# A change to a kernel

A Trainium2 kernel in raw Bass. Each change is traced through the code before it is run; then its result is given, and at the end why.

## The inputs

The reference program's inputs, by name, type and shape:

~~~text
x: float32 [12500, 64]
src: int32 [200000]
dst: int32 [200000]
edge_attr_32: float32 [200000, 32]
edge_weight: float32 [200000]
edge_weight_n2: float32 [200000]
L0_gnn_Wf1: float32 [160, 64]
L0_gnn_bf1: float32 [64]
L0_gnn_Ws1: float32 [160, 64]
L0_gnn_bs1: float32 [64]
L0_gnn_gw1: float32 [64]
L0_gnn_gb1: float32 [64]
L0_gnn_gm1: float32 [64]
L0_gnn_Wf2: float32 [160, 64]
L0_gnn_bf2: float32 [64]
L0_gnn_Ws2: float32 [160, 64]
L0_gnn_bs2: float32 [64]
L0_gnn_gw2: float32 [64]
L0_gnn_gb2: float32 [64]
L0_gnn_gm2: float32 [64]
L1_gnn_W: float32 [64, 64]
L1_gnn_b: float32 [64]
L1_gnn_deg_coeff: float32 [2]
L1_gnn_coeff_param: float32 [3]
L1_gnn_scale_param: float32 [1]
~~~

## The kernel

This version passes the check below. Parts that the changes do not touch are left out, as marked.

~~~python
from contextlib import ExitStack
import numpy as np
import concourse.bass as bass
from concourse import mybir
P = 128
N, E, D, DA = 12500, 200000, 64, 32
TILES = 4
COLS = TILES * P
NT = -(-N // P)
NP = NT * P
GROUPS = 2 * (-(-E // (4 * COLS)))
PAIRS = GROUPS // 2
HALF = GROUPS * COLS
EP = 2 * HALF
SLOTS = 2 * TILES
CH = 7
CHUNKS = NT // CH
CP = CHUNKS // 2
CW = CH * D
SEARCH = 448
SC_COLS = 5
S_COLS = 100
SEARCHES = S_COLS // (2 * SC_COLS)
ACCS = 4
RUNS = SLOTS // ACCS
AROWS = NP + P
PADS_FROM = (N - (P - 1) * NT) * D
ZW = AROWS // P * D // 2
ZI = 49 * D
CLEARS = 2 * ACCS + 1 + EP // P * D // ZI
GATE_MIN = -44.0
EPS = 1e-5
SIM_EPS = 1e-8
SLOPE = 0.01
assert NT % (2 * CH) == 0 and SEARCH * SEARCH == EP and NT + 1 <= S_COLS and N > (P - 1) * NT
ALU = mybir.AluOpType
ACT = mybir.ActivationFunctionType
AX = mybir.AxisListType
F32 = mybir.dt.float32
I32 = mybir.dt.int32
BF16 = mybir.dt.bfloat16
ds = bass.ds
class Steps:
    def __init__(self, engine, sem):
        self.engine, self.sem, self.total, self.k, self.at = engine, sem, 0, 0, 0
    def begin(self, trip=0, per=0):
        self.at, self.k = self.total + trip * per, 0
    def end(self, trips=1, per=None):
        assert per is None or per == self.k, (per, self.k)
        self.total += trips * self.k
        self.at, self.k = self.total, 0
    def then(self, instruction):
        self.k += 1
        instruction.then_inc(self.sem, 1)
        self.engine.wait_ge(self.sem, self.at + self.k)
def gnn(nc, x, dst_rows, dst_blocks, dst_prev, block_last, seam_dst, src_g, src_e, dst_e, adj_e, deg_e,
        attr_t, conv, W, b, deg_coeff, coeff_param, scale_param, out):
    with ExitStack() as ctx:
        def sb(name, shape, dt=F32):
            return ctx.enter_context(nc.sbuf_tensor(name, shape, dt))
        def psum(name, shape):
            return ctx.enter_context(nc.psum_tensor(name, shape, F32))
        def sem(name):
            return ctx.enter_context(nc.semaphore(name))
        def two(name):
            return [sem(f"{name}_{i}") for i in range(2)]
        def dram(name, shape, dt=F32):
            return nc.dram_tensor(name, shape, dt).ap()
        inj_d = dram("first_edge_rows", [EP + P, D])
        sums_d = dram("running_sums", [EP + 1, D])
# ... lines 71 to 75 left out
        sums_groups = sums_d[0:EP].rearrange("(g p r) f -> g p (r f)", p=P, r=SLOTS)
        same_groups = same_d.rearrange("(g c) -> g c", c=COLS)
        ident = sb("ident", [P, P])
        ones = sb("ones", [P, P])
        before = sb("before", [P, P])
        zeros = sb("zeros", [P, ZW])
        node_id_i = sb("node_id_i", [P, S_COLS], I32)
        node_id = sb("node_id", [P, S_COLS])
        drop_i = sb("drop_i", [P, 2], I32)
        drop = sb("drop", [P, 2])
        w_dst = sb("w_dst", [P, 2, 2, P])
        w_src = sb("w_src", [P, 2, 2, P])
        w_attr = sb("w_attr", [2 * DA + 1, 2, 2, P])
        norm_w = sb("norm_w", [P, 2, 3, D])
# ... lines 90 to 93 left out
        first_idx = sb("first_idx", [P, NT])
# ... lines 95 to 97 left out
        H = sb("H", [P, NT * D])
        X = sb("X", [P, NT * D])
        put_nodes = sb("put_nodes", [P, 2, CH], I32)
        get_nodes = sb("get_nodes", [P, 2, CH], I32)
        stage = sb("stage", [P, 2, CW])
# ... lines 103 to 116 left out
        G = sb("G", [P, 2, SLOTS * D])
        xd_t = sb("xd_t", [P, 2, COLS])
        arena = sb("arena", [P, 17600])
        def carve():
            at = [0]
            def tile(*shape, dt=F32):
                n = int(np.prod(shape))
                view = arena[:, at[0]:at[0] + n]
                at[0] += n
                if dt != F32:
                    view = view.bitcast(dt)
                names = "abc"[:len(shape)]
                sizes = dict(zip(names[1:], shape[1:]))
                return view.rearrange(f"p ({' '.join(names)}) -> p {' '.join(names)}", **sizes) if len(shape) > 1 else view
            return tile
        tile = carve()
        dst_now, dst_was, src_i, dst_i = (tile(GROUPS * SLOTS, dt=I32) for _ in range(4))
        deg, deg_tmp = tile(GROUPS * SLOTS), tile(GROUPS * SLOTS)
        last_i, last_f, junk = tile(SEARCH, dt=I32), tile(SEARCH), tile(SEARCH)
        block_rows = tile(2, SC_COLS, SEARCH, dt=I32)
        search = tile(2, 3, SC_COLS)
        block_of, first, valid = tile(S_COLS), tile(S_COLS), tile(NT)
        same_all = sb("same_all", [P, EP // P], BF16)
        block_idx = sb("block_idx", [P, 2, SC_COLS], I32)
        tile = carve()
        squares = tile(NT * D)
        xs_t = tile(2, COLS)
        gv = tile(2, 2, COLS)
        soft, msg = tile(COLS), tile(COLS)
        sum_t = tile(2, COLS)
# ... lines 147 to 163 left out
        s_nodes = sem("x_loaded")
        s_search = sem("search_inputs_loaded")
        s_edges = sem("edge_scalars_loaded")
        s_weights = sem("weights_loaded")
        s_zeros = sem("zeros_set")
        s_tiles = sem("weight_tiles_zeroed")
        s_pool = sem("pool_constants")
        s_cleared = sem("tables_cleared")
        s_same_set = sem("same_set")
        s_same = sem("same_stored")
        s_dve = sem("dve_steps")
        s_act = sem("act_steps")
        s_ptick = sem("pool_waited")
        s_atick = sem("act_waited")
        s_petick = sem("pe_waited")
        s_bidx = sem("block_idx_ready")
        s_rows = two("block_rows_gathered")
        s_deg = sem("deg_ready")
        s_dega = sem("deg_activated")
        s_setup = sem("setup_done")
        s_pnodes = sem("put_nodes_ready")
        s_stage = sem("stage_ready")
        s_scat = sem("node_columns_scattered")
        s_table = two("chunk_stored")
# ... lines 188 to 245 left out
        by_sp = [s_table, s_out_st, s_stored]
        def done(rnd, h, buf, back=0):
            return h * 2 + (rnd * GROUPS + buf + 3 - back)
        def cdone(rnd, h, buf, back=0):
            return h * 2 + (rnd * CHUNKS + buf + 3 - back)
        def scattered(rnd, h, buf, column=CH):
            return h * (32 * CH) + 16 * (rnd * NT + buf * CH + column)
        def tabled(rnd, h, back=0):
            return h * 16 + 16 * (rnd * CP + 2 - back)
        def stored(rnd, h, back=0):
            return h * 16 + 16 * (rnd * PAIRS + 2 - back)
        def loaded(layer, h):
            return h * 48 + 48 * (layer * PAIRS + 1)
        def loaded_one(amount, layer, h):
            return h * amount + amount * (layer * PAIRS + 1)
        def gathered(layer, h):
            return h * (16 * SLOTS) + 16 * SLOTS * (layer * PAIRS + 1)
        def added(h, buf, run):
            return h * (16 * SLOTS) + 16 * (buf * SLOTS + run * ACCS) // 2
        def put_before(engine, h, buf):
            for half in range(2):
                if not at_start(h):
                    engine.wait_ge(s_added[half], added(h, buf, 0) - 8 * SLOTS)
        def at_start(h):
            return isinstance(h, int) and h == 0
        def all_trips(engine, body, trips):
            body(0)
            with engine.Fori(1, trips) as i:
                body(i)
        def chunk(h, buf):
            return ds(h * (2 * CW) + buf * CW, CW)
        def ccols(h, buf):
            return ds(h * (2 * CH) + buf * CH, CH)
        def nodes(ap):
            return ap.rearrange("(p t) f -> p (t f)", p=P)
        def by_node(ap):
            return ap.rearrange("p (c f) -> p c f", f=D)
        def across(ap, n):
            return ap.unsqueeze(1).to_broadcast([P, n, ap.shape[1]])
        def along(ap, n):
            return ap.unsqueeze(2).to_broadcast([P, ap.shape[1], n])
        def turned(ap, j):
            return ap.rearrange("p (q j) -> p q j", j=TILES)[:, :, j]
        def pipeline(engine, *stages, steps=None, per=0):
            def step(i, buf):
                for stage_, lag in stages:
                    h = i + (buf - lag) // 2
                    if not isinstance(h, int) or 0 <= h < PAIRS:
                        stage_(h, (buf - lag) % 2)
            lags = [lag for _, lag in stages]
            head, tail = max(1, -(-max(lags) // 2)), PAIRS - -(min(lags) // 2)
            if steps:
                steps.begin()
            for k in range(2 * head):
                step(k // 2, k % 2)
            if steps:
                steps.end()
            with engine.Fori(head, tail) as i:
                if steps:
                    steps.begin(i - head, per)
                step(i, 0)
                step(i, 1)
            if steps:
                steps.end(tail - head, per)
                steps.begin()
            for k in range(2 * tail, GROUPS + max(lags)):
                step(k // 2, k % 2)
            if steps:
                steps.end()
        block = ctx.enter_context(nc.Block())
        @block.sync
        def _(sp):
            def load(out_, in_, s):
                sp.dma_start(out_, in_).then_inc(s, 16)
# ... lines 320 to 348 left out
            for layer in range(3):
                sp.wait_ge(s_scat, 16 * NT * (layer + 1))
                sp.wait_ge(s_sget, 16 * (layer + 1))
                load(inj_d[1:2, :], seam_get[0:1, :], s_sput)
                sp.wait_ge(s_sput, 16 * (layer + 1))
                def load_idx(h, buf):
                    if not at_start(h):
                        if layer < 2:
                            sp.wait_ge(s_gath[buf], gathered(layer, h - 1))
                        else:
                            sp.wait_ge(s_used, done(0, h, buf, 2))
                    load(idx[:, buf], src_g[:, ds((h * 2 + buf) * SLOTS, SLOTS)], s_idx[buf])
                def load_group(h, buf):
                    g = h * 2 + buf
                    sp.wait_ge(s_scan, done(layer, h, buf, 2))
                    load(inj[:, buf], inj_groups[ds(g, 1)].rearrange("a p c -> p (a c)"), s_load[buf])
                    load_same(same, s_load, g, buf)
                    if layer < 2:
                        sp.wait_ge(s_gates, done(layer, h, buf, 2))
                        load(attr[0:2 * DA, buf], attr_t[ds(g, 1)].rearrange("a k c -> k (a c)"), s_attr[buf])
                def load_same(tile_, s, g, buf):
                    for half in range(2):
                        load(tile_[half * D:(half + 1) * D, buf],
                             same_groups[ds(g + half * GROUPS, 1), :].to_broadcast([D, COLS]), s[buf])
                def load_again(h, buf):
                    sp.wait_ge(s_sumt, done(layer, h, buf, 2))
                    load_same(same_sum, s_same_sum, h * 2 + buf, buf)
                def store_sums(h, buf):
                    g = h * 2 + buf
                    sp.wait_ge(s_sums, done(layer, h, buf))
                    load(sums_groups[ds(g, 1)].rearrange("a p c -> p (a c)"), sums[:, buf], s_stored[buf])
# ... lines 380 to 387 left out
                for buf in range(2):
                    sp.wait_ge(s_stored[buf], stored(layer, PAIRS - 1))
                load(seam_row[:], sums_d[EP - 2:EP - 1, :].to_broadcast([P, D]), s_seam)
                table_out = nodes((h_d, wh_d)[layer])
                with sp.Fori(0, CP) as i:
                    for buf in range(2):
                        sp.wait_ge(s_stage, cdone(layer + 1, i, buf))
                        load(table_out[:, chunk(i, buf)], stage[:, buf], s_table[buf])
                if layer == 0:
                    sp.wait_ge(s_hcopy, cdone(0, CP - 1, 1))
                    load(H[P - 1:P, PADS_FROM:NT * D], zeros[0:1, 0:NT * D - PADS_FROM], s_pads)
            for half in range(2):
                sp.wait_ge(s_added[half], 8 * GROUPS * SLOTS)
            with sp.Fori(0, CP) as i:
                for buf in range(2):
                    sp.wait_ge(s_fused, cdone(0, i, buf, 2))
                    for a in range(ACCS):
                        load(fin[:, buf, a], nodes(acc_d[a][0:NP])[:, chunk(i, buf)], s_fin[buf])
                for buf in range(2):
                    sp.wait_ge(s_result, cdone(0, i, buf))
                    load(nodes(out)[:, chunk(i, buf)], z[:, buf], s_out_st[buf])
            for buf in range(2):
                sp.wait_ge(s_out_st[buf], 16 * (CP + 1))
        @block.gpsimd
        def _(pool):
            pool.memset(ident[:], 0.0).then_inc(s_pool, 1)
            pool.memset(before[:], 1.0).then_inc(s_pool, 1)
            pool.wait_ge(s_pool, 2)
            pool.affine_select(out=ident[:], in_=ident[:], compare_op=ALU.not_equal, fill=1.0, base=0,
                               pattern=[[-1, P]], channel_multiplier=1).then_inc(s_pool, 1)
            pool.affine_select(out=before[:], in_=before[:], compare_op=ALU.is_gt, fill=0.0, base=0,
                               pattern=[[-1, P]], channel_multiplier=1).then_inc(s_pool, 1)
            pool.iota(node_id_i[:], pattern=[[1, S_COLS]], base=0, channel_multiplier=NT).then_inc(s_pool, 1)
            pool.iota(drop_i[:, 0:1], pattern=[[1, 1]], base=EP, channel_multiplier=1).then_inc(s_pool, 1)
            pool.iota(drop_i[:, 1:2], pattern=[[1, 1]], base=NP, channel_multiplier=1).then_inc(s_pool, 1)
            def wait(s, value):
                pool.wait_ge(s, value)
                pool.sem_inc(s_ptick, 1)
            def gather(out_, table_in, index, s):
                pool.indirect_dma_start(out_, None, table_in, bass.IndirectOffsetOnAxis(ap=index, axis=0)).then_inc(s, 16)
            with pool.Fori(0, SEARCHES) as i:
                for buf in range(2):
                    wait(s_bidx, cdone(0, i, buf))
                    for c in range(SC_COLS):
                        gather(block_rows[:, buf, c], dst_blocks, block_idx[:, buf, c:c + 1], s_rows[buf])
            for layer in range(3):
                if layer == 0:
                    pool.wait_ge(s_cleared, 16 * CLEARS)
                def put_rows(h):
                    for buf in range(2):
                        wait(s_pnodes, cdone(layer, h, buf))
                        wait(s_stage, cdone(layer, h, buf))
                        for c in range(CH):
                            if layer or buf or c or not at_start(h):
                                wait(s_scat, scattered(layer, h, buf, c))
                            pool.indirect_dma_start(
                                inj_d, bass.IndirectOffsetOnAxis(ap=put_nodes[:, buf, c:c + 1], axis=0),
                                stage[:, buf, c * D:(c + 1) * D], None).then_inc(s_scat, 16)
                all_trips(pool, put_rows, CP)
                table_in = (x, h_d, wh_d)[layer]
                if layer:
                    for buf in range(2):
                        pool.wait_ge(s_table[buf], tabled(layer - 1, CP - 1))
                else:
                    pool.wait_ge(s_edges, 16 * 8)
                if layer:
                    pool.wait_ge(s_sput, 16 * layer)
                gather(seam_get[:], table_in, seam_idx[:], s_sget)
                def gather_group(h, buf, first=0, to=SLOTS):
                    if first == 0:
                        wait(s_idx[buf], h * 16 + 16 * (layer * PAIRS + 1))
                        if layer < 2:
                            wait(s_gt, done(layer, h, buf, 2))
                        else:
                            wait(s_used, done(0, h, buf, 2))
                    for k in range(first, to):
                        gather(G[:, buf, k * D:(k + 1) * D], table_in, idx[:, buf, k:k + 1], s_gath[buf])
                def add_run(h, buf, run):
                    if run == 0:
                        wait(s_pidx, done(0, h, buf))
                        wait(s_put, done(0, h, buf))
                    for a in range(ACCS):
                        half = a // (ACCS // 2)
                        if a % (ACCS // 2) == 0 and (run or buf or not at_start(h)):
                            wait(s_added[half], added(h, buf, run))
                        k = run * ACCS + a
                        pool.indirect_dma_start(
                            acc_d[a], bass.IndirectOffsetOnAxis(ap=put_idx[:, buf, k:k + 1], axis=0),
                            put[:, buf, k * D:(k + 1) * D], None, compute_op=ALU.add).then_inc(s_added[half], 16)
                if layer == 2:
                    split = SLOTS - ACCS // 2
                    pipeline(pool, (lambda h, buf: gather_group(h, buf, 0, split), 0),
                             (lambda h, buf: add_run(h, buf, 0), 2),
                             (lambda h, buf: gather_group(h, buf, split, SLOTS), 0),
                             (lambda h, buf: add_run(h, buf, 1), 2))
                    break
                with pool.Fori(0, PAIRS) as i:
                    for buf in range(2):
                        gather_group(i, buf)
                for buf in range(2):
                    pool.wait_ge(s_stored[buf], stored(layer, PAIRS - 1))
                with pool.Fori(0, CP) as i:
                    for buf in range(2):
                        wait(s_gnodes, cdone(layer, i, buf))
                        for c in range(CH):
                            gather(agg[:, buf, c * D:(c + 1) * D], sums_d, get_nodes[:, buf, c:c + 1], s_agg[buf])
        @block.tensor
        def _(pe):
            pe.wait_ge(s_pool, 7)
            pe.wait_ge(s_weights, 16 * (2 * 19 + 2))
            def turn_inj(layer, h, buf):
                pe.wait_ge(s_load[buf], loaded(layer, h))
                pe.wait_ge(s_scan, done(layer, h, buf, 1))
                for j in range(TILES):
                    mm = pe.transpose(turned(ps_inj, j), inj[:, buf, j * P:(j + 1) * P], ident[:])
                mm.then_inc(s_injt, 1)
            for layer in range(2):
                def turn_rows(h, buf):
                    turn_inj(layer, h, buf)
                    pe.wait_ge(s_gath[buf], gathered(layer, h))
                    pe.wait_ge(s_xs, done(layer, h, buf, 1))
                    for j in range(TILES):
                        mm = pe.transpose(turned(ps_g, j), G[:, buf, j * P:(j + 1) * P], ident[:])
                    mm.then_inc(s_gt, 1)
# ... lines 512 to 523 left out
                def turn_sums(h, buf):
                    pe.wait_ge(s_sumt, done(layer, h, buf))
                    pe.wait_ge(s_sums, done(layer, h, buf, 1))
                    for j in range(TILES):
                        mm = pe.transpose(ps_out[:, j * P:(j + 1) * P], turned(sum_t[:, buf], j), ident[:])
                    mm.then_inc(s_turned, 1)
# ... lines 530 to 534 left out
            with pe.Fori(0, CP) as i:
                for buf in range(2):
                    pe.wait_ge(s_z, cdone(0, i, buf))
                    pe.wait_ge(s_ztc, cdone(0, i, buf, 1))
                    pe.sem_inc(s_petick, 1)
                    for c in range(CH):
                        mm = pe.transpose(ps_gv[0:D, 0, c // TILES, c % TILES * P:(c % TILES + 1) * P],
                                          z[:, buf, c * D:(c + 1) * D], ident[:])
                    mm.then_inc(s_zt, 1)
                    pe.wait_ge(s_ztc, cdone(0, i, buf))
                    pe.wait_ge(s_whc, cdone(0, i, buf, 1))
                    for c in range(CH):
                        mm = pe.matmul(ps_out[:, c * D:(c + 1) * D], x2_t[:, buf, c * P:(c + 1) * P], w_lin[:],
# ... lines 548 to 550 left out
            def turn_src_dst(h, buf):
                turn_inj(2, h, buf)
                pe.wait_ge(s_srcf, done(0, h, buf))
                pe.wait_ge(s_equal, done(0, h, buf, 2))
                for k in range(SLOTS):
                    mm = pe.transpose(spread[:, buf, k], src_f[:, buf, k:k + 1].to_broadcast([P, P]), ident[:])
                mm.then_inc(s_srcb, 1)
                pe.wait_ge(s_scan, done(2, h, buf))
                pe.wait_ge(s_sq, done(0, h, buf, 1))
                for j in range(TILES):
                    mm = pe.transpose(ps_g[:, j * P:(j + 1) * P], turned(xd_t[:, buf], j), ident[:])
                mm.then_inc(s_wt, 1)
            def combine(h, buf):
                pe.wait_ge(s_equal, done(0, h, buf))
                pe.wait_ge(s_wm, done(0, h, buf))
                pe.wait_ge(s_put, done(0, h, buf, 1))
                for k in range(SLOTS):
                    mm = pe.matmul(ps_out[:, k * D:(k + 1) * D], equal[:, buf, k * P:(k + 1) * P],
                                   w_msg[:, buf, k * D:(k + 1) * D], start=True, stop=True)
                mm.then_inc(s_comb, 1)
            pipeline(pe, (turn_src_dst, 0), (combine, 1))
        @block.scalar
        def _(act):
            steps = Steps(act, s_act)
            act.wait_ge(s_zeros, 1)
            for a in range(ACCS):
                rows_a = acc_d[a].rearrange("(p r) f -> p (r f)", p=P)
                for k in range(2):
                    act.dma_start(rows_a[:, k * ZW:(k + 1) * ZW], zeros[:]).then_inc(s_cleared, 16)
            act.dma_start(sums_d[EP:EP + 1, :], zeros[0:1, 0:D]).then_inc(s_cleared, 16)
            inj_rows = inj_d[0:EP].rearrange("(p r) f -> p (r f)", p=P)
            with act.Fori(0, EP // P * D // ZI) as i:
                act.dma_start(inj_rows[:, ds(i * ZI, ZI)], zeros[:, 0:ZI]).then_inc(s_cleared, 16)
            def wait(s, value):
                act.wait_ge(s, value)
                act.sem_inc(s_atick, 1)
            act.wait_ge(s_deg, 1)
            steps.begin()
            steps.then(nc.scalar.activation(deg_tmp, deg_tmp, ACT.Exp))
# ... lines 590 to 594 left out
            for layer in range(2):
                def copy_rows(h, buf):
                    act.wait_ge(s_gt, done(layer, h, buf))
                    act.wait_ge(s_gates, done(layer, h, buf, 2))
                    nc.scalar.copy(xs_t[:, buf], ps_g[:]).then_inc(s_xs, 1)
                def gates(h, buf):
                    act.wait_ge(s_gates, done(layer, h, buf))
                    act.wait_ge(s_msg, done(layer, h, buf, 2))
                    steps.then(nc.scalar.activation(gv[:, buf, 1], ps_gv[:, buf, 1], ACT.Abs))
                    act.wait_ge(s_fold, done(layer, h, buf))
                    both = gv[:, buf].rearrange("p k c -> p (k c)")
                    steps.then(nc.scalar.activation(both, both, ACT.Exp, scale=-1.0))
                    steps.then(nc.scalar.activation(both, both, ACT.Ln, bias=1.0))
                    nc.scalar.activation(both[:, 0:COLS], both[:, 0:COLS], ACT.Exp, scale=-1.0).then_inc(s_lns, 1)
                def copy_sums(h, buf):
                    act.wait_ge(s_turned, done(layer, h, buf))
                    act.wait_ge(s_stored[buf], stored(layer, h, 1))
                    nc.scalar.copy(sums[:, buf], ps_out[:]).then_inc(s_sums, 1)
# ... lines 613 to 616 left out
                if layer == 0:
                    with act.Fori(0, CP) as i:
                        for buf in range(2):
                            wait(s_stage, cdone(1, i, buf))
                            nc.scalar.copy(H[:, chunk(i, buf)], stage[:, buf]).then_inc(s_hcopy, 1)
                    continue
                with act.Fori(0, CP) as i:
                    for buf in range(2):
                        act.wait_ge(s_lnv, cdone(0, i, buf))
                        nc.scalar.activation(small[:, buf, 2], small[:, buf, 2], ACT.Sqrt).then_inc(s_lnr, 1)
                        wait(s_z, cdone(0, i, buf))
                        nc.scalar.copy(H[:, chunk(i, buf)], z[:, buf]).then_inc(s_hcopy, 1)
                        act.wait_ge(s_zt, cdone(0, i, buf))
                        act.wait_ge(s_wh, cdone(0, i, buf, 2))
                        for k, n in ((0, TILES * P), (1, (CH - TILES) * P)):
                            c = nc.scalar.copy(x2_t[0:D, buf, k * COLS:k * COLS + n], ps_gv[0:D, 0, k, 0:n])
                        c.then_inc(s_ztc, 1)
                        act.wait_ge(s_wh, cdone(0, i, buf))
                        act.wait_ge(s_scat, scattered(2, i, buf - 2))
                        act.wait_ge(s_table[buf], tabled(1, i, 1))
                        nc.scalar.copy(stage[:, buf], ps_out[:, 0:CW]).then_inc(s_stage, 1)
                        nc.scalar.copy(X[:, chunk(i, buf)], ps_out[:, 0:CW]).then_inc(s_whc, 1)
            def dst_rows(h, buf):
                act.wait_ge(s_wt, done(0, h, buf))
                act.wait_ge(s_wm, done(0, h, buf, 2))
                nc.scalar.copy(wc[:, buf], ps_g[:]).then_inc(s_wc, 1)
                act.wait_ge(s_n2, done(0, h, buf, 1))
                nc.scalar.activation(sq[:, 0:SLOTS * D], ps_g[:], ACT.Square)
            def copy_put(h, buf):
                act.wait_ge(s_comb, done(0, h, buf))
                put_before(act, h, buf)
                nc.scalar.copy(put[:, buf], ps_out[:]).then_inc(s_put, 1)
            def src_squares(h, buf):
                act.wait_ge(s_gath[buf], gathered(2, h))
                nc.scalar.activation(sq[:, SLOTS * D:], G[:, buf], ACT.Square).then_inc(s_sq, 1)
                act.wait_ge(s_n2, done(0, h, buf))
                nc.scalar.activation(dots[:, 3], dots[:, 3], ACT.Sqrt).then_inc(s_nn, 1)
            pipeline(act, (dst_rows, 0), (copy_put, 1), (src_squares, 0))
            with act.Fori(0, CP) as i:
                for buf in range(2):
                    act.wait_ge(s_lnv, cdone(1, i, buf))
                    nc.scalar.activation(small[:, buf, 2], small[:, buf, 2], ACT.Sqrt).then_inc(s_lnr, 1)
        @block.vector
        def _(dve):
            v = nc.vector
            steps = Steps(dve, s_dve)
            then = steps.then
            v.memset(zeros[:], 0.0).then_inc(s_zeros, 1)
            for s in by_two:
                dve.sem_inc(s, 2)
# ... lines 667 to 678 left out
            v.tensor_tensor(same_all[:], dst_now, dst_was, ALU.is_equal).then_inc(s_same_set, 1)
            then(v.tensor_copy(last_f, last_i))
            dve.wait_ge(s_pool, 7)
            then(v.tensor_copy(node_id[:], node_id_i[:]))
            then(v.tensor_copy(drop[:], drop_i[:]))
            steps.end()
            def find_block(h, buf):
                at = ds(h * (2 * SC_COLS) + buf * SC_COLS, SC_COLS)
                then(v.tensor_scalar(search[:, buf, 0], node_id[:, at], 0.0, None, ALU.add))
                for c in range(SC_COLS):
                    then(v.tensor_scalar(junk, last_f, search[:, buf, 0, c:c + 1], 0.0, ALU.is_lt, ALU.add,
                                         accum_out=search[:, buf, 1, c:c + 1]))
                then(v.tensor_scalar(search[:, buf, 2], search[:, buf, 1], float(SEARCH - 1), None, ALU.min))
                v.tensor_scalar(block_idx[:, buf], search[:, buf, 2], 0.0, None, ALU.add).then_inc(s_bidx, 1)
            def find_edge(h, buf):
                dve.wait_ge(s_rows[buf], h * (16 * SC_COLS) + 16 * SC_COLS)
                for c in range(SC_COLS):
                    then(v.tensor_scalar(junk, block_rows[:, buf, c], search[:, buf, 0, c:c + 1], 0.0, ALU.is_lt,
                                         ALU.add, accum_out=search[:, buf, 1, c:c + 1]))
                then(v.scalar_tensor_tensor(first[:, ds(h * (2 * SC_COLS) + buf * SC_COLS, SC_COLS)], search[:, buf, 2],
                                            float(SEARCH), search[:, buf, 1], ALU.mult, ALU.add))
            def lagged(now, later, trips, per):
                steps.begin()
                now(0, 0)
                steps.end()
                with dve.Fori(0, trips - 1) as i:
                    steps.begin(i, per)
                    now(i, 1)
                    later(i, 0)
                    now(i + 1, 0)
                    later(i, 1)
                steps.end(trips - 1, per)
                steps.begin()
                now(trips - 1, 1)
                later(trips - 1, 0)
                later(trips - 1, 1)
                steps.end()
            lagged(find_block, find_edge, SEARCHES, 26)
            steps.begin()
            f, e = first[:, 0:NT], first[:, 1:NT + 1]
            then(v.tensor_tensor(valid, e, f, ALU.is_gt))
            then(v.scalar_tensor_tensor(valid, node_id[:, 0:NT], float(N), valid, ALU.is_lt, ALU.mult))
            row = squares[:, 0:NT]
            then(v.tensor_scalar(row, f, float(HALF), float(EP - 1), ALU.is_ge, ALU.mult))
            then(v.scalar_tensor_tensor(row, f, 2.0, row, ALU.mult, ALU.subtract))
            then(v.scalar_tensor_tensor(first_idx[:], row, drop[:, 0:1], valid, ALU.subtract, ALU.mult))
            then(v.tensor_scalar(first_idx[:], first_idx[:], drop[:, 0:1], None, ALU.add))
            then(v.tensor_scalar(row, e, float(HALF), float(EP - 1), ALU.is_gt, ALU.mult))
            then(v.scalar_tensor_tensor(row, e, 2.0, row, ALU.mult, ALU.subtract))
            then(v.scalar_tensor_tensor(last_idx[:], row, float(EP + 2), valid, ALU.subtract, ALU.mult))
            then(v.tensor_scalar(last_idx[:], last_idx[:], float(EP), None, ALU.add))
            then(v.tensor_scalar(seam[:], f, float(HALF), None, ALU.is_lt))
            then(v.scalar_tensor_tensor(seam[:], e, float(HALF), seam[:], ALU.is_gt, ALU.mult))
            dve.wait_ge(s_edges, 16 * 8)
            then(v.tensor_scalar(deg, deg, coef_in[:, 0:1], coef_in[:, 1:2], ALU.mult, ALU.add))
            then(v.scalar_tensor_tensor(deg_tmp, deg, -1.0, deg, ALU.mult, ALU.min))
            then(v.tensor_reduce(coef[:, 4:5], coef_in[:, 2:5], AX.X, ALU.max))
            then(v.tensor_scalar(coef[:, 0:3], coef_in[:, 2:5], coef[:, 4:5], None, ALU.subtract))
            v.scalar_tensor_tensor(coef[:, 3:4], coef_in[:, 5:6], -1.0, coef_in[:, 5:6], ALU.mult,
                                   ALU.min).then_inc(s_deg, 1)
            steps.end()
            dve.wait_ge(s_nodes, 32)
            def stage_idx(rnd, h, buf):
                if rnd or not at_start(h):
                    dve.wait_ge(s_scat, scattered(rnd, h, buf - 2))
                v.tensor_scalar(put_nodes[:, buf], first_idx[:, ccols(h, buf)], 0.0, None,
                                ALU.add).then_inc(s_pnodes, 1)
            def stage_x(h):
                for buf in range(2):
                    stage_idx(0, h, buf)
                    v.tensor_scalar(stage[:, buf], X[:, chunk(h, buf)], 1.0, None, ALU.mult).then_inc(s_stage, 1)
            all_trips(dve, stage_x, CP)
            steps.begin()
            dve.wait_ge(s_dega, 1)
            then(v.scalar_tensor_tensor(deg, deg, 0.0, deg_tmp, ALU.max, ALU.add))
            then(v.tensor_tensor(deg_tmp, src_i, dst_i, ALU.not_equal))
            then(v.tensor_tensor(weight[:], weight[:], deg, ALU.mult))
            then(v.tensor_tensor(weight[:], weight[:], deg_tmp, ALU.mult))
# ... lines 757 to 764 left out
            def carry_dst(layer, h, buf):
                dve.wait_ge(s_injt, done(layer, h, buf))
                dve.wait_ge(s_load[buf], loaded(layer, h))
                if layer < 2:
                    dve.wait_ge(s_gates, done(layer, h, buf, 2))
                else:
                    dve.wait_ge(s_wt, done(0, h, buf, 2))
                dve.wait_ge(s_scan, done(layer, h, buf, 1))
                v.tensor_tensor_scan(xd_t[:, buf], same[:, buf], ps_inj[:], xd_t[:, 1 - buf, COLS - 1:COLS],
                                     ALU.mult, ALU.add).then_inc(s_scan, 1)
            def layer_norm(t, rnd, h, buf):
                m = small[:, buf]
                then(v.tensor_reduce(m[:, 0], by_node(t), AX.X, ALU.add))
                then(v.tensor_scalar(m[:, 1], m[:, 0], -1.0 / D, None, ALU.mult))
                then(v.tensor_tensor(t, by_node(t), along(m[:, 1], D), ALU.add))
                then(v.tensor_tensor(tmp[:], t, t, ALU.mult))
                then(v.tensor_reduce(m[:, 3], by_node(tmp[:]), AX.X, ALU.add))
                v.tensor_scalar(m[:, 2], m[:, 3], 1.0 / D, EPS, ALU.mult, ALU.add).then_inc(s_lnv, 1)
                dve.wait_ge(s_lnr, cdone(rnd, h, buf))
                then(v.reciprocal(m[:, 4], m[:, 2]))
                return v.tensor_tensor(t, by_node(t), along(m[:, 4], D), ALU.mult)
            for layer in range(2):
                def carry(h, buf):
                    carry_dst(layer, h, buf)
                def fold(h, buf):
                    dve.wait_ge(s_gates, done(layer, h, buf))
                    v.tensor_scalar(gv[:, buf, 0], ps_gv[:, buf, 0], GATE_MIN, None, ALU.max).then_inc(s_fold, 1)
                def messages(h, buf):
                    dve.wait_ge(s_lns, done(layer, h, buf))
# ... lines 794 to 804 left out
                def stage_get(h, buf):
                    v.tensor_scalar(get_nodes[:, buf], last_idx[:, ccols(h, buf)], 0.0, None,
                                    ALU.add).then_inc(s_gnodes, 1)
                def add_sums(h, buf):
                    hc = H[:, chunk(h, buf)]
                    then(v.tensor_tensor(by_node(tmp[:]), along(seam[:, ccols(h, buf)], D),
                                         across(seam_row[:], CH), ALU.mult))
                    dve.wait_ge(s_agg[buf], h * (16 * CH) + 16 * CH * (layer * CP + 1))
                    then(v.tensor_tensor(hc, hc, agg[:, buf], ALU.add))
                    then(v.tensor_tensor(hc, hc, tmp[:], ALU.add))
                    then(v.tensor_tensor(total[:], total[:], hc, ALU.add))
# ... lines 816 to 848 left out
                with dve.Fori(0, CP) as i:
                    steps.begin(i, 4 if layer == 0 else 20)
                    for buf in range(2):
# ... lines 852 to 855 left out
                        if layer == 0:
                            dve.wait_ge(s_table[buf], tabled(0, i, 1))
                            dve.wait_ge(s_hcopy, cdone(0, i, buf, 2))
                            v.scalar_tensor_tensor(stage[:, buf], tmp[:], SLOPE, tmp[:], ALU.mult,
                                                   ALU.max).then_inc(s_stage, 1)
                            dve.wait_ge(s_stage, cdone(1, i, buf))
                            continue
                        dve.wait_ge(s_zt, cdone(0, i, buf, 2))
                        dve.wait_ge(s_hcopy, cdone(1, i, buf, 2))
                        then(v.scalar_tensor_tensor(z[:, buf], tmp[:], SLOPE, tmp[:], ALU.mult, ALU.max))
                        then(v.tensor_tensor(z[:, buf], z[:, buf], X[:, chunk(i, buf)], ALU.add))
# ... lines 867 to 869 left out
            def last_layer(i):
                for buf in range(2):
                    carry_dst(2, i, buf)
                    dve.wait_ge(s_idx[buf], i * 16 + 16 * (2 * PAIRS + 1))
                    dve.wait_ge(s_srcb, done(0, i, buf, 2))
                    v.tensor_copy(src_f[:, buf], idx[:, buf]).then_inc(s_srcf, 1)
# ... lines 876 to 886 left out
                    put_before(dve, i, buf)
                    v.tensor_scalar(put_idx[:, buf], dots[:, 8], drop_node, None, ALU.add).then_inc(s_pidx, 1)
                    dve.wait_ge(s_wc, done(0, i, buf))
                    dve.wait_ge(s_gath[buf], gathered(2, i))
# ... lines 891 to 895 left out
                    then(v.tensor_tensor(dots[:, 4], dots[:, 1], dots[:, 2], ALU.mult))
                    v.tensor_scalar(dots[:, 3], dots[:, 4], SIM_EPS * SIM_EPS, None, ALU.max).then_inc(s_n2, 1)
                    dve.wait_ge(s_nn, done(0, i, buf))
                    then(v.reciprocal(dots[:, 5], dots[:, 3]))
# ... lines 900 to 928 left out
_OUT = (N, D)
def kernel(**inputs):
# ... lines 931 to 933 left out
    def edges(w, fill):
        padded = np.full((EP,) + w.shape[1:], fill, w.dtype)
        padded[:E] = w
        return padded
    def by_slot(w):
        return np.ascontiguousarray(w.reshape(2, GROUPS, P, TILES).transpose(2, 1, 3, 0).reshape(P, -1))
# ... lines 940 to 952 left out
    for layer in (1, 2):
# ... lines 954 to 961 left out
    ap = {k: nc.dram_tensor(f"in_{k}", w.shape, mybir.dt.from_np(w.dtype), kind="ExternalInput").ap()
          for k, w in arrays.items()}
    out = nc.dram_tensor("out", [NP, D], F32, kind="ExternalOutput").ap()
# ... lines 965 to 971 left out
~~~

## The check

Each version is built for the chip and then run in the instruction-level simulator with its race detector on. The run must end, and the outputs must be finite and agree with the reference within bounds. A version can fail by a data race, a semaphore race, a deadlock, NaN or inf, wrong values, a read of memory that it has not written, or a refusal by the build. The simulator fills memory that was never written with NaN and refuses most reads of bytes that still belong to an earlier tile.

## Change 1, to the kernel above

~~~diff
--- before.py
+++ after.py
@@ -18,21 +18,18 @@
 CP = CHUNKS // 2
 CW = CH * D
 SEARCH = 448
-SC_COLS = 5
-S_COLS = 100
-SEARCHES = S_COLS // (2 * SC_COLS)
 ACCS = 4
 RUNS = SLOTS // ACCS
 AROWS = NP + P
 PADS_FROM = (N - (P - 1) * NT) * D
 ZW = AROWS // P * D // 2
 ZI = 49 * D
-CLEARS = 2 * ACCS + 1 + EP // P * D // ZI
+CLEARS = EP // P * D // ZI
 GATE_MIN = -44.0
 EPS = 1e-5
 SIM_EPS = 1e-8
 SLOPE = 0.01
-assert NT % (2 * CH) == 0 and SEARCH * SEARCH == EP and NT + 1 <= S_COLS and N > (P - 1) * NT
+assert NT % (2 * CH) == 0 and SEARCH * SEARCH == EP and RUNS == 2 and N > (P - 1) * NT
 ALU = mybir.AluOpType
 ACT = mybir.ActivationFunctionType
 AX = mybir.AxisListType
@@ -79,8 +76,8 @@
         ones = sb("ones", [P, P])
         before = sb("before", [P, P])
         zeros = sb("zeros", [P, ZW])
-        node_id_i = sb("node_id_i", [P, S_COLS], I32)
-        node_id = sb("node_id", [P, S_COLS])
+        node_id_i = sb("node_id_i", [P, NT + 1], I32)
+        node_id = sb("node_id", [P, NT + 1])
         drop_i = sb("drop_i", [P, 2], I32)
         drop = sb("drop", [P, 2])
         w_dst = sb("w_dst", [P, 2, 2, P])
@@ -133,11 +130,11 @@
         dst_now, dst_was, src_i, dst_i = (tile(GROUPS * SLOTS, dt=I32) for _ in range(4))
         deg, deg_tmp = tile(GROUPS * SLOTS), tile(GROUPS * SLOTS)
         last_i, last_f, junk = tile(SEARCH, dt=I32), tile(SEARCH), tile(SEARCH)
-        block_rows = tile(2, SC_COLS, SEARCH, dt=I32)
-        search = tile(2, 3, SC_COLS)
-        block_of, first, valid = tile(S_COLS), tile(S_COLS), tile(NT)
+        block_rows = tile(2, CH, SEARCH, dt=I32)
+        search = tile(2, 3, CH)
+        first, valid, row = tile(NT + 1), tile(NT), tile(NT)
         same_all = sb("same_all", [P, EP // P], BF16)
-        block_idx = sb("block_idx", [P, 2, SC_COLS], I32)
+        block_idx = sb("block_idx", [P, 2, CH], I32)
         tile = carve()
         squares = tile(NT * D)
         xs_t = tile(2, COLS)
@@ -168,7 +165,8 @@
         s_zeros = sem("zeros_set")
         s_tiles = sem("weight_tiles_zeroed")
         s_pool = sem("pool_constants")
-        s_cleared = sem("tables_cleared")
+        s_cleared = two("first_edge_rows_cleared")
+        s_tables = sem("other_tables_cleared")
         s_same_set = sem("same_set")
         s_same = sem("same_stored")
         s_dve = sem("dve_steps")
@@ -178,6 +176,8 @@
         s_petick = sem("pe_waited")
         s_bidx = sem("block_idx_ready")
         s_rows = two("block_rows_gathered")
+        s_end_idx = sem("end_block_idx_ready")
+        s_end_rows = sem("end_block_gathered")
         s_deg = sem("deg_ready")
         s_dega = sem("deg_activated")
         s_setup = sem("setup_done")
@@ -286,14 +286,14 @@
             return ap.unsqueeze(2).to_broadcast([P, ap.shape[1], n])
         def turned(ap, j):
             return ap.rearrange("p (q j) -> p q j", j=TILES)[:, :, j]
-        def pipeline(engine, *stages, steps=None, per=0):
+        def pipeline(engine, *stages, steps=None, per=0, pairs=PAIRS, peel=0):
             def step(i, buf):
                 for stage_, lag in stages:
                     h = i + (buf - lag) // 2
-                    if not isinstance(h, int) or 0 <= h < PAIRS:
+                    if not isinstance(h, int) or 0 <= h < pairs:
                         stage_(h, (buf - lag) % 2)
             lags = [lag for _, lag in stages]
-            head, tail = max(1, -(-max(lags) // 2)), PAIRS - -(min(lags) // 2)
+            head, tail = max(1, -(-max(lags) // 2)) + peel, pairs - -(min(lags) // 2)
             if steps:
                 steps.begin()
             for k in range(2 * head):
@@ -308,7 +308,7 @@
             if steps:
                 steps.end(tail - head, per)
                 steps.begin()
-            for k in range(2 * tail, GROUPS + max(lags)):
+            for k in range(2 * tail, 2 * pairs + max(lags)):
                 step(k // 2, k % 2)
             if steps:
                 steps.end()
@@ -417,7 +417,7 @@
                                pattern=[[-1, P]], channel_multiplier=1).then_inc(s_pool, 1)
             pool.affine_select(out=before[:], in_=before[:], compare_op=ALU.is_gt, fill=0.0, base=0,
                                pattern=[[-1, P]], channel_multiplier=1).then_inc(s_pool, 1)
-            pool.iota(node_id_i[:], pattern=[[1, S_COLS]], base=0, channel_multiplier=NT).then_inc(s_pool, 1)
+            pool.iota(node_id_i[:], pattern=[[1, NT + 1]], base=0, channel_multiplier=NT).then_inc(s_pool, 1)
             pool.iota(drop_i[:, 0:1], pattern=[[1, 1]], base=EP, channel_multiplier=1).then_inc(s_pool, 1)
             pool.iota(drop_i[:, 1:2], pattern=[[1, 1]], base=NP, channel_multiplier=1).then_inc(s_pool, 1)
             def wait(s, value):
@@ -425,25 +425,31 @@
                 pool.sem_inc(s_ptick, 1)
             def gather(out_, table_in, index, s):
                 pool.indirect_dma_start(out_, None, table_in, bass.IndirectOffsetOnAxis(ap=index, axis=0)).then_inc(s, 16)
-            with pool.Fori(0, SEARCHES) as i:
-                for buf in range(2):
-                    wait(s_bidx, cdone(0, i, buf))
-                    for c in range(SC_COLS):
-                        gather(block_rows[:, buf, c], dst_blocks, block_idx[:, buf, c:c + 1], s_rows[buf])
+            pool.wait_ge(s_end_idx, 1)
+            gather(block_rows[:, 1, 0], dst_blocks, block_idx[:, 1, 0:1], s_end_rows)
+            def find_column(h, buf, c):
+                if c == 0:
+                    wait(s_bidx, cdone(0, h, buf))
+                gather(block_rows[:, buf, c], dst_blocks, block_idx[:, buf, c:c + 1], s_rows[buf])
+            def put_column(layer, h, buf, c):
+                if c == 0:
+                    wait(s_pnodes, cdone(layer, h, buf))
+                    wait(s_stage, cdone(layer, h, buf))
+                if layer or buf or c or not at_start(h):
+                    wait(s_scat, scattered(layer, h, buf, c))
+                else:
+                    for half in range(2):
+                        pool.wait_ge(s_cleared[half], 8 * CLEARS)
+                pool.indirect_dma_start(
+                    inj_d, bass.IndirectOffsetOnAxis(ap=put_nodes[:, buf, c:c + 1], axis=0),
+                    stage[:, buf, c * D:(c + 1) * D], None).then_inc(s_scat, 16)
             for layer in range(3):
-                if layer == 0:
-                    pool.wait_ge(s_cleared, 16 * CLEARS)
-                def put_rows(h):
-                    for buf in range(2):
-                        wait(s_pnodes, cdone(layer, h, buf))
-                        wait(s_stage, cdone(layer, h, buf))
-                        for c in range(CH):
-                            if layer or buf or c or not at_start(h):
-                                wait(s_scat, scattered(layer, h, buf, c))
-                            pool.indirect_dma_start(
-                                inj_d, bass.IndirectOffsetOnAxis(ap=put_nodes[:, buf, c:c + 1], axis=0),
-                                stage[:, buf, c * D:(c + 1) * D], None).then_inc(s_scat, 16)
-                all_trips(pool, put_rows, CP)
+                stages = []
+                for c in range(CH):
+                    if layer == 0:
+                        stages.append((lambda h, buf, c=c: find_column(h, buf, c), 0))
+                    stages.append((lambda h, buf, c=c: put_column(layer, h, buf, c), 0 if layer else 3))
+                pipeline(pool, *stages, pairs=CP)
                 table_in = (x, h_d, wh_d)[layer]
                 if layer:
                     for buf in range(2):
@@ -484,6 +490,7 @@
                 with pool.Fori(0, PAIRS) as i:
                     for buf in range(2):
                         gather_group(i, buf)
+                pool.wait_ge(s_tables, 16 * (2 * ACCS + 1))
                 for buf in range(2):
                     pool.wait_ge(s_stored[buf], stored(layer, PAIRS - 1))
                 with pool.Fori(0, CP) as i:
@@ -573,14 +580,21 @@
         def _(act):
             steps = Steps(act, s_act)
             act.wait_ge(s_zeros, 1)
+            inj_rows = inj_d[0:EP].rearrange("(p r) f -> p (r f)", p=P)
+            def clear_rows(i):
+                for buf in range(2):
+                    if not at_start(i):
+                        act.wait_ge(s_cleared[buf], i * 16)
+                    act.dma_start(inj_rows[:, ds(i * (2 * ZI) + buf * ZI, ZI)],
+                                  zeros[:, 0:ZI]).then_inc(s_cleared[buf], 16)
+            all_trips(act, clear_rows, CLEARS // 2)
+            for buf in range(2):
+                act.wait_ge(s_cleared[buf], 8 * CLEARS)
             for a in range(ACCS):
                 rows_a = acc_d[a].rearrange("(p r) f -> p (r f)", p=P)
                 for k in range(2):
-                    act.dma_start(rows_a[:, k * ZW:(k + 1) * ZW], zeros[:]).then_inc(s_cleared, 16)
-            act.dma_start(sums_d[EP:EP + 1, :], zeros[0:1, 0:D]).then_inc(s_cleared, 16)
-            inj_rows = inj_d[0:EP].rearrange("(p r) f -> p (r f)", p=P)
-            with act.Fori(0, EP // P * D // ZI) as i:
-                act.dma_start(inj_rows[:, ds(i * ZI, ZI)], zeros[:, 0:ZI]).then_inc(s_cleared, 16)
+                    act.dma_start(rows_a[:, k * ZW:(k + 1) * ZW], zeros[:]).then_inc(s_tables, 16)
+            act.dma_start(sums_d[EP:EP + 1, :], zeros[0:1, 0:D]).then_inc(s_tables, 16)
             def wait(s, value):
                 act.wait_ge(s, value)
                 act.sem_inc(s_atick, 1)
@@ -682,47 +696,53 @@
             then(v.tensor_copy(node_id[:], node_id_i[:]))
             then(v.tensor_copy(drop[:], drop_i[:]))
             steps.end()
-            def find_block(h, buf):
-                at = ds(h * (2 * SC_COLS) + buf * SC_COLS, SC_COLS)
-                then(v.tensor_scalar(search[:, buf, 0], node_id[:, at], 0.0, None, ALU.add))
-                for c in range(SC_COLS):
+            def stage_idx(rnd, h, buf):
+                if rnd or not at_start(h):
+                    dve.wait_ge(s_scat, scattered(rnd, h, buf - 2))
+                v.tensor_scalar(put_nodes[:, buf], first_idx[:, ccols(h, buf)], 0.0, None,
+                                ALU.add).then_inc(s_pnodes, 1)
+            def find_blocks(at, buf, n):
+                then(v.tensor_scalar(search[:, buf, 0, 0:n], node_id[:, at], 0.0, None, ALU.add))
+                for c in range(n):
                     then(v.tensor_scalar(junk, last_f, search[:, buf, 0, c:c + 1], 0.0, ALU.is_lt, ALU.add,
                                          accum_out=search[:, buf, 1, c:c + 1]))
-                then(v.tensor_scalar(search[:, buf, 2], search[:, buf, 1], float(SEARCH - 1), None, ALU.min))
-                v.tensor_scalar(block_idx[:, buf], search[:, buf, 2], 0.0, None, ALU.add).then_inc(s_bidx, 1)
-            def find_edge(h, buf):
-                dve.wait_ge(s_rows[buf], h * (16 * SC_COLS) + 16 * SC_COLS)
-                for c in range(SC_COLS):
+                then(v.tensor_scalar(search[:, buf, 2, 0:n], search[:, buf, 1, 0:n], float(SEARCH - 1), None, ALU.min))
+                return v.tensor_scalar(block_idx[:, buf, 0:n], search[:, buf, 2, 0:n], 0.0, None, ALU.add)
+            def find_edges(at, buf, n):
+                for c in range(n):
                     then(v.tensor_scalar(junk, block_rows[:, buf, c], search[:, buf, 0, c:c + 1], 0.0, ALU.is_lt,
                                          ALU.add, accum_out=search[:, buf, 1, c:c + 1]))
-                then(v.scalar_tensor_tensor(first[:, ds(h * (2 * SC_COLS) + buf * SC_COLS, SC_COLS)], search[:, buf, 2],
-                                            float(SEARCH), search[:, buf, 1], ALU.mult, ALU.add))
-            def lagged(now, later, trips, per):
-                steps.begin()
-                now(0, 0)
-                steps.end()
-                with dve.Fori(0, trips - 1) as i:
-                    steps.begin(i, per)
-                    now(i, 1)
-                    later(i, 0)
-                    now(i + 1, 0)
-                    later(i, 1)
-                steps.end(trips - 1, per)
-                steps.begin()
-                now(trips - 1, 1)
-                later(trips - 1, 0)
-                later(trips - 1, 1)
-                steps.end()
-            lagged(find_block, find_edge, SEARCHES, 26)
+                then(v.scalar_tensor_tensor(first[:, at], search[:, buf, 2, 0:n], float(SEARCH),
+                                            search[:, buf, 1, 0:n], ALU.mult, ALU.add))
+            def find_block(h, buf):
+                find_blocks(ccols(h, buf), buf, CH).then_inc(s_bidx, 1)
+            def find_edge(h, buf):
+                dve.wait_ge(s_rows[buf], h * (16 * CH) + 16 * CH)
+                find_edges(ccols(h, buf), buf, CH)
+            def stage_x(h, buf):
+                now = ccols(h, buf)
+                f, e, ok, r, idx_now = (w[:, at] for w, at in (
+                    (first, now), (first, ds(h * (2 * CH) + buf * CH + 1, CH)), (valid, now), (row, now),
+                    (first_idx, now)))
+                then(v.tensor_tensor(ok, e, f, ALU.is_gt))
+                then(v.scalar_tensor_tensor(ok, node_id[:, now], float(N), ok, ALU.is_lt, ALU.mult))
+                then(v.tensor_scalar(r, f, float(HALF), float(EP - 1), ALU.is_ge, ALU.mult))
+                then(v.scalar_tensor_tensor(r, f, 2.0, r, ALU.mult, ALU.subtract))
+                then(v.scalar_tensor_tensor(idx_now, r, drop[:, 0:1], ok, ALU.subtract, ALU.mult))
+                then(v.tensor_scalar(idx_now, idx_now, drop[:, 0:1], None, ALU.add))
+                stage_idx(0, h, buf)
+                v.tensor_scalar(stage[:, buf], X[:, chunk(h, buf)], 1.0, None, ALU.mult).then_inc(s_stage, 1)
+            steps.begin()
+            end = slice(NT, NT + 1)
+            find_blocks(end, 1, 1).then_inc(s_end_idx, 1)
+            dve.wait_ge(s_end_rows, 16)
+            find_edges(end, 1, 1)
+            steps.end()
+            dve.wait_ge(s_nodes, 32)
+            pipeline(dve, (find_block, 0), (find_edge, 1), (stage_x, 2), steps=steps, per=2 * (CH + 2 + CH + 1 + 6),
+                     pairs=CP, peel=1)
             steps.begin()
             f, e = first[:, 0:NT], first[:, 1:NT + 1]
-            then(v.tensor_tensor(valid, e, f, ALU.is_gt))
-            then(v.scalar_tensor_tensor(valid, node_id[:, 0:NT], float(N), valid, ALU.is_lt, ALU.mult))
-            row = squares[:, 0:NT]
-            then(v.tensor_scalar(row, f, float(HALF), float(EP - 1), ALU.is_ge, ALU.mult))
-            then(v.scalar_tensor_tensor(row, f, 2.0, row, ALU.mult, ALU.subtract))
-            then(v.scalar_tensor_tensor(first_idx[:], row, drop[:, 0:1], valid, ALU.subtract, ALU.mult))
-            then(v.tensor_scalar(first_idx[:], first_idx[:], drop[:, 0:1], None, ALU.add))
             then(v.tensor_scalar(row, e, float(HALF), float(EP - 1), ALU.is_gt, ALU.mult))
             then(v.scalar_tensor_tensor(row, e, 2.0, row, ALU.mult, ALU.subtract))
             then(v.scalar_tensor_tensor(last_idx[:], row, float(EP + 2), valid, ALU.subtract, ALU.mult))
@@ -737,17 +757,6 @@
             v.scalar_tensor_tensor(coef[:, 3:4], coef_in[:, 5:6], -1.0, coef_in[:, 5:6], ALU.mult,
                                    ALU.min).then_inc(s_deg, 1)
             steps.end()
-            dve.wait_ge(s_nodes, 32)
-            def stage_idx(rnd, h, buf):
-                if rnd or not at_start(h):
-                    dve.wait_ge(s_scat, scattered(rnd, h, buf - 2))
-                v.tensor_scalar(put_nodes[:, buf], first_idx[:, ccols(h, buf)], 0.0, None,
-                                ALU.add).then_inc(s_pnodes, 1)
-            def stage_x(h):
-                for buf in range(2):
-                    stage_idx(0, h, buf)
-                    v.tensor_scalar(stage[:, buf], X[:, chunk(h, buf)], 1.0, None, ALU.mult).then_inc(s_stage, 1)
-            all_trips(dve, stage_x, CP)
             steps.begin()
             dve.wait_ge(s_dega, 1)
             then(v.scalar_tensor_tensor(deg, deg, 0.0, deg_tmp, ALU.max, ALU.add))
~~~

### Trace

1. The hunks in diff order.
 - Constants: the `SC_COLS` family goes, `CLEARS` counts only edge-row clears, and the assert gains `RUNS == 2`.
 - `node_id_i` and `node_id` shrink to NT+1 columns.
 - Arena: `block_rows` and `search` go to CH columns, as does `block_idx` outside it; `block_of` goes; `first` shrinks; `row` is new.
 - Semaphores: `s_cleared` becomes a pair; `s_tables`, `s_end_idx` and `s_end_rows` are new.
 - `pipeline` gains `pairs` and `peel`.
 - Pool: shorter iota, one end gather, `find_column` and `put_column` pipelined, and an `s_tables` wait before the `agg` gathers.
 - ACT: `inj_d` clears first, two in flight, then `acc_d` and `sums_d`.
 - DVE: search, index arithmetic and `stage_x` merge into one pipeline; the remaining `last_idx` arithmetic follows it.

2. Constants. NT=98, CP=7, CH=7, EP=200704=448², HALF=100352, SLOTS=8, ACCS=4, RUNS=2, ZI=3136, and EP//P·D=100352, so CLEARS=32. The assert holds: 98%14=0 and 12500>127·98=12446. The node tables need columns 0..98, which is 99. `s_pool` still gets 2+2+3=7 increments.

3. Space. Four int tiles of 1568 end at 6272; `deg` and `deg_tmp` at 9408; `last_i`, `last_f` and `junk` at 10752; `block_rows` at 17024; `search` at 17066; `first` at 17165; `valid` at 17263; `row` at 17361. The arena holds 17600, so this fits. Outside it the change is −4−4+16=+8 bytes a partition.

4. Clears. `clear_rows(0)` issues two DMAs unwaited; trips 1..15 wait for `i * 16` on their own parity, so one DMA is in flight per semaphore. Sixteen per parity give 256 = `8 * CLEARS`. The last column offset is 15·6272+3136=97216, ending at 100352 exactly. `zeros` is ordered by `s_zeros`. ACT waits for 256 on both before the other clears, and Pool waits for 256 on both before its first put. No clear can land on a scattered row.

5. Does removing the `acc_d` and `sums_d` clears from the early wait expose a reader? `s_tables` gets 8+1=9 DMAs, 144. Pool waits for `16 * (2 * ACCS + 1)`=144 in layer 0 before gathering row EP of `sums_d`, and the accumulates into `acc_d` come later on Pool. SP reads `acc_d` only after `s_added`. SP's stores cover `sums_d[0:EP]`, disjoint from row EP. That ordering is complete.

6. Pool pipeline, layer 0. Lags are 0 and 3: head=2, tail=7. k=0,1,2 only find, since put h is −2, −1, −1. k=3 finds chunk 3 and puts chunk 0, with h the integer 0, so the `s_cleared` branch runs there instead of a scatter wait. In Fori(2,7), i=2 puts (0,1), waiting for `s_scat` 16·(7+c), then (1,0), waiting from 224. At i=6 the puts are (4,1) and (5,0). The tail k=14..16 puts (5,1), (6,0), (6,1). All 14 chunks are put once. The search skips h≥7. In layers 1 and 2 lag 0 gives head 1, and the first wait is 1568 or 3136, as before. The lambdas bind c by default and read `layer` while it is current.

7. DVE pipeline, lags 0, 1, 2 with peel 1: head=2, tail=7. k=2 runs block 2, edge 1, stage 0; k=3 runs block 3, edge 2, stage 1. Both stages have integer h=0 and no `s_scat` wait. Fori starts at i=2, so `stage_x(1, 0)` waits for 224+16·(−14+7)=112 and (1,1) for 224, never a negative number. Tail k=14 runs edge 13 and stage 12; k=15 runs stage 13. Steps: a block has 1+7+1=9, an edge 7+1=8, a stage 6; twice 23 is 46, equal to `per`. `end` asserts this match.

8. Could the shifted `e` slice read a `first` column before it is written? Stage k−2 reads column 7(k−2)+7, the first column of chunk k−1, whose `find_edge` runs earlier in the same step and whose write is waited on by `then`. Stage 13 reads column 98, written by `find_edges(end, 1, 1)` before the pipeline. No unwritten read follows.

9. End column. `find_blocks(end, 1, 1)` raises `s_end_idx`; Pool gathers into `block_rows[:, 1, 0]`; DVE waits for `s_end_rows` 16. Only afterwards does `find_block(0, 1)` overwrite `search` and `block_idx` parity 1. `s_rows[1]` does not count this gather, so h=0 waits for exactly 112.

10. Reuse of search buffers. `find_block(i, 0)` follows `find_edge(i-1, 0)`, which waited for every gather of that parity (112·i) and then finished its reads. So `block_idx` may be rewritten, and the next gathers start after `s_bidx`, raised after those reads. Parity 1 is alike: edge (i−1,1) is in step (i,0) and block (i,1) in step (i,1). Seven DMAs share `s_rows[buf]`, but the wait is for the full total and no later increment can fill it. The Trainium skill's DMA page asks for that, warning that partial counts prove nothing.

11. Reuse of `stage` and `put_nodes`. `stage_x` for chunk k−2 waits for the puts of chunk k−4, the chunk that last used that parity. `first_idx` is completed through `then` before the copy to `put_nodes`. X is covered by `dve.wait_ge(s_nodes, 32)`, now ahead of the pipeline.

12. Can DVE and Pool block one another? DVE step k needs Pool's gathers for chunk k−1 and puts for chunk k−4, both in Pool step k−1. Pool step k needs `s_bidx` k, raised at the head of DVE step k, and stage k−3, from DVE step k−1. Dependencies only go back. At k=3 Pool also waits for ACT's clears, which depend only on `s_zeros`; ACT's later `s_deg` wait follows them. No cycle exists.

13. Values. The six stage operations repeat the removed full-width formulas on slices, with the same `valid`, `drop` and HALF terms. `valid` is complete across 98 columns before `last_idx` uses it, and `row` is its own tile instead of part of `squares`.

14. Do arena bytes collide later? The `last_idx` arithmetic now runs after the last stage, so Pool can finish `s_scat` 1568 and SP can start loading while DVE still reads `first`, `valid` and `row` at 17066..17361. Of the loads, G, `stage` and `xd_t` are not arena tiles; the declarations of `inj`, `idx` and `attr` are left out. `same` comes from bf16 `same_all`, and plain DMA copies from SP cannot cast; the carve helper's bitcast would double the element count against the named sizes, so a bf16 arena tile does not fit it. ACT writes no arena tile before `s_deg`, raised after this arithmetic. The later carve's printed tiles end at 11392; lines 147 to 163 are left out, so a tile at 17066 or an early memset below the grown `block_rows` cannot be excluded, and none is shown.

15. Weighing. No printed line yields a fault: trip counts, step totals, semaphore totals and buffer lifetimes agree. The riskiest new access is the shifted read of `first`, closed by the order of `find_edge` before `stage_x` plus the end column computed first. The remaining risk is an unseen arena tile, which would show as a data race. The forecast is a pass.

Verdict before the run: it passes the check (chance of passing: 83 in 100).

### Result

The version passed the check.

## Why change 1 passed

A near version failed with a semaphore race:

~~~text
SemaphoreRace: Activation (I-5021) waits for semaphore $107 first_edge_rows_cleared >= 16, which can be met by Activation (I-2681) (incremented it to 16) and also by Activation (I-2683) (incremented it to 48): on hardware the wait may pass after either.
~~~

From that version to this one:

~~~diff
--- before.py
+++ after.py
@@ -26,5 +26,4 @@
 ZI = 49 * D
 CLEARS = EP // P * D // ZI
-CLEARS_OUT = 3
 GATE_MIN = -44.0
 EPS = 1e-5
@@ -167,5 +166,5 @@
         s_tiles = sem("weight_tiles_zeroed")
         s_pool = sem("pool_constants")
-        s_cleared = sem("first_edge_rows_cleared")
+        s_cleared = two("first_edge_rows_cleared")
         s_tables = sem("other_tables_cleared")
         s_same_set = sem("same_set")
@@ -440,5 +439,6 @@
                     wait(s_scat, scattered(layer, h, buf, c))
                 else:
-                    pool.wait_ge(s_cleared, 16 * CLEARS)
+                    for half in range(2):
+                        pool.wait_ge(s_cleared[half], 8 * CLEARS)
                 pool.indirect_dma_start(
                     inj_d, bass.IndirectOffsetOnAxis(ap=put_nodes[:, buf, c:c + 1], axis=0),
@@ -583,11 +583,12 @@
             inj_rows = inj_d[0:EP].rearrange("(p r) f -> p (r f)", p=P)
             def clear_rows(i):
-                act.dma_start(inj_rows[:, ds(i * ZI, ZI)], zeros[:, 0:ZI]).then_inc(s_cleared, 16)
-            for i in range(CLEARS_OUT):
-                clear_rows(i)
-            with act.Fori(CLEARS_OUT, CLEARS) as i:
-                act.wait_ge(s_cleared, i * 16 - 16 * (CLEARS_OUT - 1))
-                clear_rows(i)
-            act.wait_ge(s_cleared, 16 * CLEARS)
+                for buf in range(2):
+                    if not at_start(i):
+                        act.wait_ge(s_cleared[buf], i * 16)
+                    act.dma_start(inj_rows[:, ds(i * (2 * ZI) + buf * ZI, ZI)],
+                                  zeros[:, 0:ZI]).then_inc(s_cleared[buf], 16)
+            all_trips(act, clear_rows, CLEARS // 2)
+            for buf in range(2):
+                act.wait_ge(s_cleared[buf], 8 * CLEARS)
             for a in range(ACCS):
                 rows_a = acc_d[a].rearrange("(p r) f -> p (r f)", p=P)
~~~

ACT keeps two edge-row clears in flight, which is where a partial semaphore count could creep in. The line that prevents it is `act.wait_ge(s_cleared[buf], i * 16)` with `s_cleared = two("first_edge_rows_cleared")`. At trip i, exactly i clears of that half have been issued, so 16·i is reached only when all of them are done, and no later clear exists yet to supply it. Trip 1 waits for 16 after one clear; trip 15 waits for 240 after fifteen. Pool and ACT then wait for `8 * CLEARS` = 256 on each half, which is 16 clears, its full total.

The near version put three clears on one semaphore before its first wait. Its trip 3 wait was 16·3 − 16·2 = 16 while the count could run to 48. That matches the message: the `>= 16` wait could be met by I-2681, to 16, or by I-2683, to 48. I-2681 and I-2683 are likely the first and third clears. Its closing `16 * CLEARS` = 512 wait was a full total and is not the wait in the message.

The deciding rule, from the message, is that a wait must not be satisfiable by different increments. The Trainium skill's DMA page agrees: use one semaphore per in-flight slot, because two DMAs sharing one can fill each other's count. The near version's wait only throttled zero writes to disjoint columns; its effect on a chip is not run.

The trace in hindsight. The forecast was right. Step 4 decided it: "one DMA is in flight per semaphore", with totals of 256, is the property the near version lacked. Step 15 ranks the shifted read of `first` as riskiest instead, though its order stands in the code.

Step 14 is false in a side remark: "would double the element count against the named sizes". `dict(zip(names[1:], shape[1:]))` names only the later sizes, so a bf16 tile's leading size would be inferred at double rather than clash. `same_all`, which the step names, is allocated by `sb`, outside the arena. The step also counts `stage` and `xd_t` among the loads, but DVE and ACT write `stage` and the DVE scan writes `xd_t`; both are outside the arena all the same.

Step 14 rested partly on left-out lines for the later arena tiles; the pass settles, in the simulator, that no such collision was reported. These recounts agree: 17361 of 17600 arena words, 46 steps, waits 112 and 224.

To carry over. When DMA issue is throttled by waits on completions, check at each wait that the value equals everything issued so far on that semaphore, or that each increment it leaves out is ordered after those it counts; with several in flight and unordered, and a wait for only some of them, give each in-flight slot its own semaphore.
